# A change to a kernel

A Trainium2 kernel in raw Bass. Each change is traced through the code before it is run; then its result is given, and at the end why.

## The inputs

From the reference program:

~~~python
kernel_name = 'mk_recurrent_d4_jaxref_r8_4d6f2a'
~~~

The reference program's inputs, by name, type and shape:

~~~text
L0_attn_x: float32 [16, 256, 128]
L0_attn_Wq: float32 [128, 512]
L0_attn_Wk: float32 [128, 512]
L0_attn_Wv: float32 [128, 512]
L0_attn_betas: float32 [1, 8, 1, 64]
L0_attn_Wo: float32 [512, 128]
L0_ffn_W_fc: float32 [512, 128]
L0_ffn_ln_w: float32 [512]
L0_ffn_ln_b: float32 [512]
L0_ffn_W_proj: float32 [128, 512]
L1_attn_W_qkv: float32 [128, 384]
L1_attn_b_qkv: float32 [384]
L1_attn_W_proj: float32 [128, 128]
L1_attn_b_proj: float32 [128]
L1_ffn_router_kernel_DE: float32 [128, 8]
L1_ffn_kernel_gating_EDF: float32 [8, 128, 256]
L1_ffn_kernel_up_EDF: float32 [8, 128, 256]
L1_ffn_kernel_down_EFD: float32 [8, 256, 128]
L2_attn_Wq: float32 [128, 128]
L2_attn_bq: float32 [128]
L2_attn_Wk: float32 [128, 128]
L2_attn_bk: float32 [128]
L2_attn_Wv: float32 [128, 128]
L2_attn_bv: float32 [128]
L2_attn_Wo: float32 [128, 128]
L2_attn_bo: float32 [128]
L2_attn_beta: float32 [1]
L2_ffn_wg: float32 [128, 8]
L2_ffn_w1: float32 [8, 128, 512]
L2_ffn_b1: float32 [8, 512]
L2_ffn_w2: float32 [8, 512, 128]
L2_ffn_b2: float32 [8, 128]
L3_attn_in_proj_w: float32 [512, 128]
L3_attn_conv_w: float32 [256, 4]
L3_attn_conv_b: float32 [256]
L3_attn_x_proj_w: float32 [96, 256]
L3_attn_dt_proj_w: float32 [256, 64]
L3_attn_dt_proj_b: float32 [256]
L3_attn_A_log: float32 [256, 16]
L3_attn_D: float32 [256]
L3_attn_out_proj_w: float32 [128, 256]
L3_ffn_Wq: float32 [128, 128]
L3_ffn_bq: float32 [128]
L3_ffn_Wk: float32 [128, 128]
L3_ffn_bk: float32 [128]
L3_ffn_Wv: float32 [128, 128]
L3_ffn_bv: float32 [128]
L3_ffn_Wo: float32 [128, 128]
L3_ffn_bo: float32 [128]
L3_ffn_Wg: float32 [128, 8]
L3_ffn_bg: float32 [8]
L3_ffn_W1: float32 [8, 128, 512]
L3_ffn_b1: float32 [8, 512]
L3_ffn_W2: float32 [8, 512, 128]
L3_ffn_b2: float32 [8, 128]
L3_ffn_g1: float32 [128]
L3_ffn_be1: float32 [128]
L3_ffn_g2: float32 [128]
L3_ffn_be2: float32 [128]
~~~

## The kernel

This version passes the check below. Parts that the changes do not touch are left out, as marked.

~~~python
from contextlib import ExitStack
import concourse.bass as bass
from concourse import mybir
ALU = mybir.AluOpType
ACT = mybir.ActivationFunctionType
AX = mybir.AxisListType.X
F32 = mybir.dt.float32
P = 128
NSEQ, T, D = 16, 256, 128
TILES = T // P
LN_EPS = 1e-5
LAYERS = 4
H0, DK0, SEG = 8, 64, 32
F0 = 512
NCH0 = H0 * DK0 // P
# ... lines 16 to 25 left out
def layer_norm_buffers(nc, ctx, c):
# ... lines 27 to 30 left out
    c.minus_half = ctx.enter_context(nc.sbuf_tensor("minus_half", [P, 8], F32))
# ... lines 32 to 36 left out
    before = nc.snapshot_sems()
# ... lines 38 to 54 left out
def norm_power(nc, c, s, m):
    nc.gpsimd.wait_ge(s.var_ready, m + 1)
    nc.gpsimd.tensor_tensor(c.rstd[:, :], c.var_eps[:, :], c.minus_half[:, 0:TILES], ALU.pow).then_inc(s.rstd_ready, 1)
# ... lines 58 to 62 left out
        done = nc.vector.tensor_scalar(c.xn[:, a, :], c.x[:, 2 * m + a, :], c.meanvar[:, a, 0:1],
                                       c.rstd[:, a:a + 1], ALU.subtract, ALU.mult)
# ... lines 65 to 68 left out
        done = nc.tensor.transpose(bank[:, a * P:(a + 1) * P], c.xn[:, a, :], c.ident[:, :])
# ... lines 70 to 141 left out
def setup(nc, ctx, ctx01, A, c):
    def sb_all(name, shape):
        return ctx.enter_context(nc.sbuf_tensor(name, shape, F32))
    def sb(name, shape):
        return ctx01.enter_context(nc.sbuf_tensor(name, shape, F32))
    layer_norm_buffers(nc, ctx, c)
    c.x = sb_all("x", [P, TILES * (NSEQ + 2), D])
    c.ident = sb_all("ident", [P, P])
    c.iota8 = sb_all("iota8", [P, 8])
    c.row_mask = sb_all("row_mask", [P, GR])
    c.cos1, c.sin1 = (sb_all(name, [P, TILES, 2 * H1 * HD1 // 2]) for name in ("cos1", "sin1"))
    c.w2 = {}
    c.w2_attn = sb_all("l2_attn", [P, 8, D])
    for i, name in enumerate(("Wq", "Wk", "Wv", "Wo", "bq", "bk", "bv", "bo")):
        c.w2[name] = c.w2_attn[:, i, :]
    c.beta = sb_all("beta", [P, 1])
    c.same_head = sb_all("same_head", [P, 3, P])
    c.until = sb_all("until", [P, P])
    c.wg2 = sb_all("wg2", [P, E2])
    c.w12, c.b12 = sb_all("w12", [P, E2, F2]), sb_all("b12", [P, E2, F2 // P])
    c.w22 = sb_all("w22", [P, E2, F2 // P, D])
    c.w2_loaded = ctx.enter_context(nc.semaphore("w2_loaded"))
    c.W2_ALL = 16 * 16
    c.wq0, c.wk0, c.wv0 = sb("wq0", [P, H0 * DK0]), sb("wk0", [P, H0 * DK0]), sb("wv0", [P, H0 * DK0])
    c.wo0 = sb("wo0", [P, NCH0, D])
    c.gate = sb("gate", [P, H0 * DK0])
    c.gate1m = sb("gate1m", [P, H0 * DK0])
    c.lnw0 = sb("lnw0", [P, F0 // P])
    c.lnb0 = sb("lnb0", [P, F0 // P])
    c.wfcT = sb("wfcT", [P, F0])
    c.wprojT = sb("wprojT", [P, F0 // P, D])
    c.head_block = sb("head_block", [P, P])
    c.mem_mask = sb("mem_mask", [P, 3 * P])
    c.causal = sb("causal", [P, 3 * P])
    c.wqkv1, c.bqkv1 = sb("wqkv1", [P, 3 * D]), sb("bqkv1", [P, 3 * D])
    c.wproj1, c.bproj1 = sb("wproj1", [P, D]), sb("bproj1", [P, D])
    c.router1 = sb("router1", [P, E1])
    c.gating1, c.up1 = sb("gating1", [P, E1, F1]), sb("up1", [P, E1, F1])
# ... lines 180 to 308 stand in the diff
            return ctx.enter_context(nc.sbuf_tensor("a0_" + name, shape, F32))
        def sem(name):
            return layer_semaphore(nc, "l0_" + name)
        bank = ctx.enter_context(nc.psum_tensor("l0_bank", [P, 8, 512], F32))
        DEN, MEM, OUT, ROW = 2, 3, 5, 6
        NG = T // SEG
        AG = TILES * H0 // 2
        KF = F0 // P
        WIDE = 3 * P
        xnT = sb("xnT", [P, 2, T])
        qk = sb("qk", [P, NCH0, 2, T])
        low = sb("low", [P, NCH0, 2 * T])
        pos = sb("pos", [P, 2, NCH0, 2, T])
        zsum = sb("zsum", [P, NCH0, NG + 1])
        zcum = sb("zcum", [P, NCH0, NG + 1])
        keep = sb("keep", [P, 2, NG + 1])
        qz = sb("qz", [P, NCH0, T])
        lden = sb("lden", [P, 2, 2 * T])
        rden = sb("rden", [P, 2, T])
        vdot = sb("vdot", [P, 2, TILES, H0 * DK0])
        vmem = sb("vmem", [P, 2, TILES, H0 * DK0])
        top = sb("top", [P, 2, AG])
        shifted = sb("shifted", [P, 2, AG, SEG])
        total = sb("total", [P, AG, 2])
        recip = sb("recip", [P, AG, 2])
        probsT = sb("probsT", [P, 2, AG, P])
        memT = sb("memT", [P, 2, 2, WIDE])
        attT = sb("attT", [P, NCH0, T])
        h = sb("h", [P, TILES, F0])
        hstats = sb("hstats", [P, TILES, 6])
        hmv = sb("hmv", [P, TILES, 2])
        hve, hneg, hrstd, hbias = (sb(k, [P, TILES]) for k in ("hve", "hneg", "hrstd", "hbias"))
# ... lines 341 to 346 stand in the diff
        qk_taken = sem("qk_taken")
        low_exp = sem("low_exp")
        pos_ready = sem("pos_ready")
        qz_ready = sem("qz_ready")
        den_in_psum = sem("den_in_psum")
        ln_done = sem("ln_done")
# ... lines 353 to 368 left out
        hn_ready = sem("hn_ready")
        hT_in_psum = sem("hT_in_psum")
        hT_copied = sem("hT_copied")
        sz_in_psum = sem("sz_in_psum")
        th_ready = sem("th_ready")
# ... lines 374 to 379 stand in the diff
                pe.wait_ge(s.xn_ready, m + 1)
                if later(m):
                    pe.wait_ge(ln_done, 2 * m)
                for a in range(TILES):
                    done = nc.tensor.transpose(bank[:, DEN, a * P:(a + 1) * P], c.xn[:, a, :], c.ident[:, :])
                done.then_inc(s.xnT_in_psum, 1)
            def project_qk(m, par, j):
                if j == 0:
                    pe.wait_ge(xnT_copied, m + 1)
                if j < 2 and later(m):
                    pe.wait_ge(sz_taken, TILES * m + j - 1)
                if j >= 2:
                    pe.wait_ge(qk_taken, NCH0 * m + j - 1)
                cols = slice(j * P, (j + 1) * P)
                nc.tensor.matmul(bank[:, j % 2, 0:T], c.wq0[:, cols], xnT[:, par, :], start=True, stop=True)
                nc.tensor.matmul(bank[:, j % 2, T:2 * T], c.wk0[:, cols], xnT[:, par, :],
                                 start=True, stop=True).then_inc(qk_in_psum, 1)
            def project_v(m, par, a):
                pe.wait_ge(qk_taken, NCH0 * m + 3 + a)
                nc.tensor.matmul(bank[:, a, :], xnT[:, par, a * P:(a + 1) * P], c.wv0[:, :],
                                 start=True, stop=True).then_inc(v_in_psum, 1)
            def denominators(m, half):
                pe.wait_ge(qz_ready, 2 * m + half + 1)
# ... lines 403 to 410 left out
            def own_scores(m):
                pe.wait_ge(qk_taken, NCH0 * m + NCH0)
# ... lines 413 to 426 left out
            def memory_scores(n, par, j):
                pe.wait_ge(posq_ready, 2 * n + j // 2 + 1)
                pe.wait_ge(mem_masked, NCH0 * n + j + 1)
# ... lines 430 to 440 left out
            def heads_out(n, par, j):
# ... lines 442 to 446 left out
                pe.wait_ge(mem_masked, NCH0 * n + j + 2)
                cols = slice(j % 2 * T, j % 2 * T + T)
                for step in range(4):
                    for odd in range(2):
# ... lines 451 to 461 left out
                        done = nc.tensor.matmul(out, left, right, start=(step == 0), stop=(step == 3),
                                                tile_position=(0, DK0 * odd))
                done.then_inc(out_done, 1)
            def turn_hidden(n, a):
                pe.wait_ge(hn_ready, TILES * n + a + 1)
                for j in range(KF):
                    done = nc.tensor.transpose(bank[:, ROW + a, j * P:(j + 1) * P], h[:, a, j * P:(j + 1) * P],
                                               c.ident[:, :])
                done.then_inc(hT_in_psum, 1)
            def project_out(n, a):
# ... lines 472 to 475 left out
                for j in range(KF):
                    nc.tensor.matmul(bank[:, a, 0:D], hT[:, a, j, :], c.wprojT[:, j, :],
                                     start=(j == 0), stop=(j == KF - 1))
                for j in range(NCH0):
                    done = nc.tensor.matmul(bank[:, a, D:2 * D], attT[:, j, a * P:(a + 1) * P], c.wo0[:, j, :],
                                            start=(j == 0), stop=(j == NCH0 - 1))
                done.then_inc(sz_in_psum, 1)
            pe.sem_inc(sz_taken, TILES)
# ... lines 484 to 496 stand in the diff
                for par in range(2):
                    n = 2 * m + par
                    turn_x(n + 1)
                    for a in range(TILES):
                        hidden(n, par, a)
                    memory_scores(n, par, 1)
                    for j in range(NCH0):
                        project_qk(n + 1, 1 - par, j)
# ... lines 505 to 521 left out
        def _(act):
# ... lines 523 to 526 left out
            def copy_qk(m, j):
                act.wait_ge(qk_in_psum, NCH0 * m + j + 1)
# ... lines 529 to 535 left out
            def invert(m, half):
                act.wait_ge(den_in_psum, 2 * m + half + 1)
                v.activation(lden[:, half, :], bank[:, DEN, :], ACT.Ln).then_inc(ln_done, 1)
                v.drain()
                if later(2 * m + half):
                    act.wait_ge(posq_ready, 2 * m + half)
                v.activation(rden[:, :, :].rearrange("p i t -> p (i t)"), lden[:, half, :], ACT.Exp, scale=-1.0).then_inc(rden_ready, 1)
            def exponentials(m):
                for odd in range(2):
# ... lines 545 to 550 stand in the diff
                copy_qk(0, j)
            for half in range(2):
# ... lines 553 to 558 stand in the diff
                    def apply_norm(a):
                        v.activation(h[:, a, :], h[:, a, :], ACT.Identity, bias=hbias[:, a:a + 1],
                                     scale=hrstd[:, a:a + 1]).then_inc(hn_ready, 1)
                    def copy_hT(a):
                        act.wait_ge(hT_in_psum, TILES * n + a + 1)
                        for j in range(KF):
                            done = v.activation(hT[:, a, j, :], bank[:, ROW + a, j * P:(j + 1) * P], ACT.Identity,
                                                bias=c.lnb0[:, j:j + 1], scale=c.lnw0[:, j:j + 1])
                        done.then_inc(hT_copied, 1)
                    def copy_attT(half):
                        act.wait_ge(out_done, NCH0 * n + 2 * half + 2 + NCH0)
                        v.activation(attT[:, 2 * half:2 * half + 2, :].rearrange("p i t -> p (i t)"), bank[:, OUT, :],
# ... lines 571 to 585 left out
                    for half in range(2):
                        invert(n + 1, half)
                    copy_attT(1)
                    exponentials(n + 1)
                    load_gelu_tanh(nc)
                    for a in range(TILES):
                        act.wait_ge(sz_in_psum, TILES * n + a + 1)
# ... lines 593 to 599 stand in the diff
                nc.gpsimd.tensor_tensor(hrstd[:, :], hve[:, :], c.minus_half[:, 0:TILES], ALU.pow)
                nc.gpsimd.drain()
                nc.gpsimd.tensor_tensor(hbias[:, :], hneg[:, :], hrstd[:, :], ALU.mult).then_inc(hrstd_ready, 1)
                norm_power(nc, c, s, n + 2)
        @block.vector
        def _(dve):
            v = nc.vector
            def elu_plus_1(m, par, j):
                dve.wait_ge(low_exp, NCH0 * m + j + 1)
                v.scalar_tensor_tensor(
                    out=pos[:, par, j, :, :].rearrange("p a t -> p (a t)"),
                    in0=qk[:, j, :, :].rearrange("p a t -> p (a t)"), scalar=0.0,
                    in1=low[:, j, :], op0=ALU.max, op1=ALU.add).then_inc(pos_ready, 1)
            def times_z(m, par, half):
                pairs = slice(2 * half, 2 * half + 2)
                v.drain()
                v.tensor_reduce(zsum[:, pairs, 1:], pos[:, par, pairs, 1, :].rearrange("p j (g t) -> p j g t", t=SEG),
                                AX, ALU.add)
                v.drain()
                v.tensor_tensor_scan(zcum[:, pairs, :].rearrange("p j g -> p (j g)"),
                                     keep[:, :, :].rearrange("p j g -> p (j g)"),
                                     zsum[:, pairs, :].rearrange("p j g -> p (j g)"), 0.0, ALU.mult, ALU.add)
                v.drain()
                v.tensor_tensor(qz[:, pairs, :].rearrange("p j (g t) -> p j g t", t=SEG),
                                pos[:, par, pairs, 0, :].rearrange("p j (g t) -> p j g t", t=SEG),
                                zcum[:, pairs, 0:NG].unsqueeze(3).to_broadcast([P, 2, NG, SEG]), ALU.mult)\
                    .then_inc(qz_ready, 1)
            def share_q(m, par, half):
                pairs = slice(2 * half, 2 * half + 2)
                dve.wait_ge(rden_ready, 2 * m + half + 1)
                v.tensor_tensor(pos[:, par, pairs, 0, :], pos[:, par, pairs, 0, :], rden[:, :, :], ALU.mult)\
                    .then_inc(posq_ready, 1)
            def take_v(m, par, a):
                dve.wait_ge(v_in_psum, TILES * m + a + 1)
                if a == 0 and later(m - 1):
                    dve.wait_ge(out_done, NCH0 * m)
                v.tensor_tensor(vdot[:, par, a, :], bank[:, a, :], c.gate1m[:, :], ALU.mult)
                v.tensor_tensor(vmem[:, par, a, :], bank[:, a, :], c.gate[:, :], ALU.mult).then_inc(v_taken, 1)
            def mask_memory(n, j):
                dve.wait_ge(mem_scores, NCH0 * n + j + 1)
                dve.wait_ge(out_done, NCH0 * n + j + NCH0 - 1)
# ... lines 641 to 643 left out
            def shift_scores(m):
                def dots(odd):
                    return bank[:, ROW + odd, 0:AG * SEG].rearrange("p (h k) -> p h k", h=AG)
                for odd in range(2):
                    dve.wait_ge(scores_in_psum, 2 * m + odd + 1)
                    v.tensor_reduce(top[:, odd, :], dots(odd), AX, ALU.max)
                v.drain()
                for odd in range(2):
                    v.tensor_tensor(shifted[:, odd, :, :], dots(odd), bcast(top[:, odd, :], SEG), ALU.subtract)\
                        .then_inc(shifted_ready, 1)
            def divide_probs(m):
                for odd in range(2):
                    dve.wait_ge(exp_ready, 2 * m + odd + 1)
                    v.tensor_reduce(total[:, :, odd], shifted[:, odd, :, :], AX, ALU.add)
# ... lines 658 to 660 left out
                for odd in range(2):
                    v.tensor_tensor(shifted[:, odd, :, :], shifted[:, odd, :, :], bcast(recip[:, :, odd], SEG),
                                    ALU.mult)
                v.drain()
            def turn_probs(odd):
                for g in range(P // SEG):
# ... lines 667 to 688 stand in the diff
            norm_apply(nc, c, s, 1, False)
            divide_probs(0)
            with dve.Fori(0, NSEQ // 2) as m:
                for par in range(2):
                    n = 2 * m + par
# ... lines 694 to 705 left out
                    elu_plus_1(n + 1, 1 - par, 0)
                    elu_plus_1(n + 1, 1 - par, 1)
                    times_z(n + 1, 1 - par, 0)
# ... lines 709 to 733 left out
def layer1(nc, c):
    with ExitStack() as ctx:
        def sb(name, shape, dtype=F32):
            return ctx.enter_context(nc.sbuf_tensor("b1_" + name, shape, dtype))
        def sem(name):
            return layer_semaphore(nc, "l1_" + name)
        bank = ctx.enter_context(nc.psum_tensor("l1_bank", [P, 8, 512], F32))
        WIDE = 3 * P
        KF = F1 // P
# ... lines 743 to 753 left out
        neg = sb("neg", [P, 4, WIDE])
# ... lines 755 to 765 left out
        th = sb("th", [P, 2, KF * T])
# ... lines 767 to 805 left out
        block = ctx.enter_context(nc.Block())
        @block.tensor
        def _(pe):
# ... lines 809 to 954 left out
            pe.wait_ge(c.w1_loaded, c.W1_ALL)
# ... lines 956 to 967 left out
        def _(act):
# ... lines 969 to 990 left out
            def tanh_gate(n, e):
# ... lines 992 to 994 left out
                nc.scalar.activation(th[:, e % 2, :], bank[:, 5, :], ACT.Tanh, scale=0.5).then_inc(th_ready, 1)
# ... lines 996 to 1061 left out
        def _(pool):
            norm_power(nc, c, s, 0)
            with pool.Fori(0, NSEQ - 1) as n:
                norm_power(nc, c, s, n + 1)
        @block.vector
        def _(dve):
# ... lines 1068 to 1097 left out
            def best(m):
                route_best(nc, r, m)
                v.tensor_tensor(diff[:, :], r.best[:, :, 1], r.best[:, :, 0], ALU.subtract).then_inc(diff_ready, 1)
# ... lines 1101 to 1158 left out
            def take_s(n):
                dve.wait_ge(s_in_psum, n + 1)
                v.tensor_tensor(s_out[:, :, :], bank[:, 1:3, WIDE:],
                                c.bproj1[:, :].unsqueeze(1).to_broadcast([P, TILES, D]), ALU.add).then_inc(s_taken, 1)
# ... lines 1163 to 1210 left out
            dve.wait_ge(c.w1_loaded, c.W1_ALL)
# ... lines 1212 to 1227 left out
RT2 = RB2 * TILES
TPB = 256
def l2_memory(nc, ctx, c):
# ... lines 1231 to 1233 left out
    c.b22_loaded = ctx.enter_context(nc.semaphore("b22_loaded"))
    c.gate_all2 = ctx.enter_context(nc.sbuf_tensor("l2_gate_all", [P, NTK], F32))
def l2_attention(nc, c):
    with ExitStack() as ctx:
        def sb(name, shape, dtype=F32):
            return ctx.enter_context(nc.sbuf_tensor("c2_" + name, shape, dtype))
        def sem(name):
            return layer_semaphore(nc, "l2_" + name)
        RB, RT = RB2, RT2
        ROUND = 2 * RB
        assert NSEQ == 2 * ROUND
        turn_bank, lg_bank, cnt_bank, qk_bank, v_bank, att_bank, den_bank, s_bank = (
            ctx.enter_context(nc.psum_tensor(f"l2_{k}_bank", [P, 512], F32))
            for k in ("turn", "lg", "cnt", "qk", "v", "att", "den", "s"))
        ones = sb("ones", [P, T])
# ... lines 1249 to 1264 left out
        most, total, top, recip, place, gate = (sb(k, [P, RT]) for k in ("most", "total", "top", "recip", "place", "gate"))
# ... lines 1266 to 1307 left out
        block = ctx.enter_context(nc.Block())
        @block.sync
        def _(sp):
            sp.dma_start(trash[:, :], c.A["const_trash"]).then_inc(trash_loaded, 16)
            with nc.allow_non_contiguous_dma("columns of small parameters"):
                for dst, src in c.w3_loads:
                    sp.dma_start(dst, src).then_inc(c.w3_loaded, 16)
            sp.dma_start(c.b22[:, :, :], c.A["L2_ffn_b2"].partition_broadcast(P)).then_inc(c.b22_loaded, 16)
        @block.tensor
        def _(pe):
            pe.wait_ge(c.w2_loaded, c.W2_ALL)
# ... lines 1319 to 1341 left out
            def project_qk(m, q):
                pe.wait_ge(xnT_ready, m + 1)
                if later(m):
                    pe.wait_ge(qk_exped, m)
                for i in range(2):
                    done = nc.tensor.matmul(qk_bank[:, i * T:(i + 1) * T], proj[:, i, :], xnT[:, q % 2, :],
                                            start=True, stop=True)
                done.then_inc(qk_in_psum, 1)
# ... lines 1350 to 1399 left out
        def _(act):
            act.wait_ge(c.w2_loaded, c.W2_ALL)
            nc.scalar.activation(c.beta[:, :], c.beta[:, :], ACT.Exp).then_inc(beta_exp, 1)
# ... lines 1403 to 1452 left out
        def _(pool):
# ... lines 1454 to 1463 left out
            pool.wait_ge(c.x2_zeroed, 16)
            nc.gpsimd.drain()
            with pool.Fori(0, NSEQ // ROUND) as m:
                for q in range(ROUND):
                    n, batch = ROUND * m + q, 2 * m + q // RB
                    if q % RB == 0:
                        half = place_col[:, RT * (q // RB):RT * (q // RB + 1)]
# ... lines 1471 to 1491 left out
        def _(dve):
# ... lines 1493 to 1547 left out
            def shift_logits(n):
# ... lines 1549 to 1552 left out
                v.tensor_tensor(logits[:, :, :], rows, bcast(most[:, :], E2), ALU.subtract).then_inc(logits_taken, 1)
# ... lines 1554 to 1570 left out
            def find_slots(batch, half):
# ... lines 1572 to 1593 left out
                v.tensor_copy(slot[:, half, :], where[:, :]).then_inc(slots_ready, 1)
# ... lines 1595 to 1621 left out
            with dve.Fori(0, NSEQ // ROUND) as m:
                for q in range(ROUND):
                    n, batch, half = ROUND * m + q, 2 * m + q // RB, q // RB
                    two, three = (n + k if q + k <= ROUND else ROUND + (q + k) % ROUND for k in (2, 3))
# ... lines 1626 to 1648 left out
def l2_experts(nc, c):
    with ExitStack() as ctx:
        def sb(name, shape, dtype=F32):
            return ctx.enter_context(nc.sbuf_tensor("c2e_" + name, shape, dtype))
        def sem(name):
            return layer_semaphore(nc, "l2e_" + name)
        NT = NSEQ * T // TPB
        KF = F2 // P
# ... lines 1657 to 1689 left out
        block = ctx.enter_context(nc.Block())
# ... lines 1691 to 1693 left out
        def _(sp):
            def rows(dram, t):
                return dram[TPB * t:TPB * (t + 1), :].rearrange("(a p) d -> p a d", p=P)
            for t in range(NT):
                if t >= XB:
                    sp.wait_ge(xgT_in_psum, t - XB + 1)
                    sp.wait_ge(place_ready, t - XB + 1)
                sp.dma_start(xg[:, t % XB, :, :], rows(c.x2_sorted, t)).then_inc(xg_loaded[t % XB], 16)
                if t == XB:
                    for dst, src in zip((in_proj, x_proj, dt_proj, out_proj), c.w3_raw):
                        sp.dma_start(dst[tuple(slice(None) for _ in dst.shape)], src).then_inc(raw_loaded, 16)
            for i in range(2):
                sp.wait_ge(yo_stored[i], 16 * TILES * (NT // 2))
            for g in range(0, NGR, 2):
                sp.dma_start(z[:, g, :, :], group_rows(g)).then_inc(z_loaded[g], 16)
        @block.gpsimd
        def _(pool):
            for t in range(NT):
                pool.wait_ge(place_ready, t + 1)
                pool.wait_ge(yo_ready, t + 1)
                for a in range(TILES):
                    nc.gpsimd.indirect_dma_start(c.y2_rows, bass.IndirectOffsetOnAxis(ap=place[:, t, a:a + 1], axis=0),
                                                 yo[:, t % 2, a, :], None).then_inc(yo_stored[t % 2], 16)
        @block.tensor
        def _(pe):
# ... lines 1719 to 1768 left out
        def _(act):
            for t in range(NT):
                e = t * TPB // CAP2
                if t >= 2:
                    act.wait_ge(y_in_psum, t - 1)
                for k in range(KF):
                    if k % 2 == 0:
                        act.wait_ge(hid_in_psum, 2 * t + k // 2 + 1)
                    done = nc.scalar.activation(hid[:, t % 2, k, :], hid_bank[t % 2][:, k, :], ACT.Gelu_apprx_tanh,
                                                bias=c.b12[:, e, k:k + 1])
                done.then_inc(hid_ready, 1)
            for i in range(2):
                act.wait_ge(yo_stored[i], 16 * TILES * (NT // 2))
            for g in range(1, NGR, 2):
                act.dma_start(z[:, g, :, :], group_rows(g)).then_inc(z_loaded[g], 16)
            for g in range(NGR):
                act.wait_ge(z_loaded[g], 16)
                for i in range(G):
                    t = G * g + i
                    done = nc.scalar.activation(z[:, g, i, :], z[:, g, i, :], ACT.Silu, scale=c.gate_all2[:, t:t + 1])
                done.then_inc(z_ready, 1)
        @block.vector
        def _(dve):
# ... lines 1792 to 1837 left out
def layer3_weights(nc, ctx, A, c):
    def sb(name, shape):
        return ctx.enter_context(nc.sbuf_tensor("w3_" + name, shape, F32))
# ... lines 1841 to 1844 left out
    w.o, w.bo = sb("o", [P, D]), sb("bo", [P, D])
    w.g, w.bg = sb("g", [P, E3]), sb("bg", [P, E3])
    w.w1, w.b1 = sb("w1", [P, E3, F3]), sb("b1", [P, E3, F3 // P])
    w.w2, w.b2 = sb("w2", [P, E3, F3 // P, D]), sb("b2", [E3, D])
# ... lines 1849 to 1854 left out
    c.w3_loaded = ctx.enter_context(nc.semaphore("w3_loaded"))
# ... lines 1856 to 1872 left out
    for dst, name in ((w.bo, "bo"), (w.bg, "bg"), (w.g1, "g1"), (w.be1, "be1"), (w.g2, "g2"), (w.be2, "be2")):
        c.w3_loads.append((dst[:, :], A[f + name].partition_broadcast(P)))
    c.W3_ALL = 16 * len(c.w3_loads)
def layer3(nc, c):
    w = c.w3
    with ExitStack() as ctx:
        def sb(name, shape, dtype=F32):
            return ctx.enter_context(nc.sbuf_tensor("d3_" + name, shape, dtype))
        def sem(name):
            return layer_semaphore(nc, "l3_" + name)
        bank = ctx.enter_context(nc.psum_tensor("l3_bank", [P, 8, 512], F32))
        front, back = bank[:, 4:8, :], bank[:, 0:4, :]
        KF = F3 // P
# ... lines 1886 to 1931 left out
        def carve(name, shape, dtype=F32):
            if dtype != F32:
                return sb(name, shape, dtype)
            lo, size = sum(spare_used), shape[1] * (shape[2] if len(shape) > 2 else 1)
# ... lines 1936 to 2007 left out
        gate_ready = sem("gate_ready")
        th_z_ready = sem("th_z_ready")
        block = ctx.enter_context(nc.Block())
        @block.tensor
        def _(pe):
# ... lines 2013 to 2044 left out
            def turn_heads(i, banks):
                for j in range(NBLK):
                    for a in range(TILES):
                        cols = slice(j % 2 * T + a * P, j % 2 * T + (a + 1) * P)
# ... lines 2049 to 2110 left out
            with pe.Fori(0, NSEQ // 4) as m:
                for q in range(4):
                    n, par = 4 * m + q, q % 2
                    def heads_out(blk):
# ... lines 2115 to 2117 left out
                        cols = T * (blk % 2)
# ... lines 2119 to 2206 left out
        def _(act):
# ... lines 2208 to 2270 left out
            with act.Fori(0, NSEQ // 4) as m:
                for q in range(4):
# ... lines 2273 to 2310 left out
                    act.wait_ge(gate_ready, n + 1)
# ... lines 2312 to 2318 left out
        def _(pool):
# ... lines 2320 to 2366 left out
        def _(sp):
            def load(k, par, row):
                sp.dma_start(bct[:, k, :, :], bc_dram[par, row:row + SG, :].partition_broadcast(P))\
                    .then_inc(bct_loaded[k], 16)
            sp.wait_ge(xdbl_ready, 1)
            sp.dma_start(bc_dram[0], xdbl[RANK:, :]).then_inc(bc_stored, 16)
            sp.wait_ge(bc_stored, 16)
            for k in range(NG):
                load(k, 0, SG * k)
            with sp.Fori(0, NSEQ // 4) as m:
                for q in range(4):
                    n, par = 4 * m + q, q % 2
                    for k in range(NG):
                        sp.wait_ge(bct_read[k], 2 * n + 1)
                        load(k, par, NS + SG * k)
                    sp.wait_ge(xdbl_ready, n + 2)
                    sp.dma_start(bc_dram[1 - par], xdbl[RANK:, :]).then_inc(bc_stored, 16)
                    sp.wait_ge(bc_stored, 16 * n + 32)
                    load(0, 1 - par, 0)
                    for k in range(1, NG):
                        sp.wait_ge(bct_read[k], 2 * n + 2)
                        load(k, 1 - par, SG * k)
            for k in range(NG):
                sp.wait_ge(bct_loaded[k], 16 * (2 * NSEQ + 1))
        @block.vector
        def _(dve):
# ... lines 2393 to 2412 left out
            bq = w.bqkv[:, 0:2, :].rearrange("p i d -> p (i d)")
            bv = w.bqkv[:, 2, :].rearrange("p (h v) -> p h v", v=HD3)
            def take_qkv(m, a):
                dve.wait_ge(qkv_in_psum, TILES * m + a + 1)
                v.tensor_tensor(qkv[:, a, :], bank[:, 6 + a, 0:2 * D], bq, ALU.add)
                v.tensor_tensor(vaug[:, a, :, 0:HD3], bank[:, 6 + a, 2 * D:3 * D].rearrange("p (h v) -> p h v", v=HD3),
                                bv, ALU.add).then_inc(qkv_taken, 1)
            def rotate(a):
                v.drain()
                for i in range(2):
                    part = qkv[:, a, i * D:(i + 1) * D].rearrange("p (h o k) -> p h o k", h=H3, o=2)
                    lo, hi = part[:, :, 0, :], part[:, :, 1, :]
# ... lines 2425 to 2477 left out
            def heads_max(n, blk):
                dve.wait_ge(scores_in_psum, NBLK * n + blk + 1)
                banks = back if blk % 2 else front
                v.tensor_reduce(qk[:, :, 0, GR * blk:GR * (blk + 1), HD3].rearrange("p a h -> p h a"),
                                banks.rearrange("p h (a t) -> p h a t", a=TILES),
                                AX, ALU.max, negate=True).then_inc(max_ready, 1)
# ... lines 2484 to 2503 left out
            with dve.Fori(0, NSEQ // 4) as m:
                for q in range(4):
# ... lines 2506 to 2604 left out
                    inner_apply(rows[:, :, :], w.g2, w.be2, 2 * n + 2).then_inc(gate_ready, 1)
# ... lines 2606 to 2622 left out
def store(nc, c, out):
    with ExitStack() as ctx:
        stored = ctx.enter_context(nc.semaphore("stored"))
        block = ctx.enter_context(nc.Block())
        @block.sync
        def _(sp):
            rows = out.rearrange("b (a p) d -> p (b a) d", p=P)
            sp.dma_start(rows, c.x[:, 0:TILES * NSEQ, :]).then_inc(stored, 16)
            sp.wait_ge(stored, 16)
def program(nc, A, out):
    with ExitStack() as ctx:
        c = Core()
        c.A = A
        c.x2_sorted = nc.dram_tensor("x2_sorted", (TRASH2 + RT2 * P, D + 1), F32, kind="Internal").ap()
        c.y2_rows = nc.dram_tensor("y2_rows", (TRASH2 + P, D), F32, kind="Internal").ap()
# ... lines 2638 to 2651 left out
def shape_constants():
# ... lines 2653 to 2656 left out
    k = {"const_iota8": np.tile(np.arange(8, dtype=f), (P, 1)),
         "const_causal": np.concatenate([tri, np.zeros((P, P), f), tri], 1),
         "const_row_mask": ((i[:, None] // HD1) % GR == np.arange(GR)[None, :]).astype(f)}
# ... lines 2660 to 2668 left out
    k["const_cos1"] = np.tile(np.cos(angle).astype(f), (1, 2 * H1))
    k["const_sin1"] = np.tile(np.sin(angle).astype(f), (1, 2 * H1))
# ... lines 2671 to 2686 left out
~~~

## The check

Each version is built for the chip and then run in the instruction-level simulator with its race detector on. The run must end, and the outputs must be finite and agree with the reference within bounds. A version can fail by a data race, a semaphore race, a deadlock, NaN or inf, wrong values, a read of memory that it has not written, or a refusal by the build. The simulator fills memory that was never written with NaN and refuses most reads of bytes that still belong to an earlier tile.

## Change 1, to the kernel above

~~~diff
--- before.py
+++ after.py
@@ -180,129 +180,7 @@
     c.down1 = sb("down1", [P, E1, F1 // P, D])
     c.w1_loaded = ctx.enter_context(nc.semaphore("w1_loaded"))
     c.W1_ALL = 13 * 16
-    c.x_loaded = ctx.enter_context(nc.semaphore("x_loaded"))
-    c.w0_loaded = ctx.enter_context(nc.semaphore("w0_loaded"))
-    consts_made = ctx.enter_context(nc.semaphore("consts_made"))
-    zeros_made = ctx.enter_context(nc.semaphore("zeros_made"))
     c.x2_zeroed = ctx.enter_context(nc.semaphore("x2_zeroed"))
-    gate_ready = ctx.enter_context(nc.semaphore("gate_ready"))
-    abs_sums = ctx.enter_context(nc.semaphore("abs_sums"))
-    totals = ctx.enter_context(nc.semaphore("totals"))
-    ternary = ctx.enter_context(nc.semaphore("ternary"))
-    turned = ctx.enter_context(nc.semaphore("turned"))
-    out_copied = ctx.enter_context(nc.semaphore("ternary_copied"))
-    with ExitStack() as tmp:
-        wfc = tmp.enter_context(nc.sbuf_tensor("wfc", [P, F0 // P, D], F32))
-        wproj = tmp.enter_context(nc.sbuf_tensor("wproj", [P, F0], F32))
-        ones = tmp.enter_context(nc.sbuf_tensor("ones", [P, P], F32))
-        sums = tmp.enter_context(nc.sbuf_tensor("abs_sum", [P, 2], F32))
-        limit = tmp.enter_context(nc.sbuf_tensor("limit", [P, 4], F32))
-        neg = tmp.enter_context(nc.sbuf_tensor("neg", [P, 2, F0], F32))
-        bank = [tmp.enter_context(nc.psum_tensor(f"setup_bank{i}", [P, 512], F32)) for i in range(3)]
-        block = tmp.enter_context(nc.Block())
-        @block.sync
-        def _(sp):
-            sp.dma_start(wfc[:, :, :], A["L0_ffn_W_fc"].rearrange("(c p) d -> p c d", p=P)).then_inc(c.w0_loaded, 16)
-            sp.dma_start(wproj[:, :], A["L0_ffn_W_proj"]).then_inc(c.w0_loaded, 16)
-            x_rows = A["L0_attn_x"].rearrange("b (a p) d -> p (b a) d", p=P)
-            sp.dma_start(c.x[:, 0:TILES * NSEQ, :], x_rows).then_inc(c.x_loaded, 16)
-            sp.dma_start(c.wq0[:, :], A["L0_attn_Wq"]).then_inc(c.w0_loaded, 16)
-            sp.dma_start(c.wk0[:, :], A["L0_attn_Wk"]).then_inc(c.w0_loaded, 16)
-            sp.dma_start(c.wv0[:, :], A["L0_attn_Wv"]).then_inc(c.w0_loaded, 16)
-            sp.dma_start(c.wo0[:, :, :], A["L0_attn_Wo"].rearrange("(c p) d -> p c d", p=P)).then_inc(c.w0_loaded, 16)
-            for dst, src in (
-                    (c.iota8[:, :], A["const_iota8"]), (c.causal[:, :], A["const_causal"]),
-                    (c.row_mask[:, :], A["const_row_mask"]),
-                    (c.cos1[:, :, :], A["const_cos1"].rearrange("(a p) k -> p a k", p=P)),
-                    (c.sin1[:, :, :], A["const_sin1"].rearrange("(a p) k -> p a k", p=P)),
-                    (c.wqkv1[:, :], A["L1_attn_W_qkv"]), (c.bqkv1[:, :], A["L1_attn_b_qkv"].partition_broadcast(P)),
-                    (c.wproj1[:, :], A["L1_attn_W_proj"]), (c.bproj1[:, :], A["L1_attn_b_proj"].partition_broadcast(P)),
-                    (c.router1[:, :], A["L1_ffn_router_kernel_DE"]),
-                    (c.gating1[:, :, :], A["L1_ffn_kernel_gating_EDF"].rearrange("e d f -> d e f")),
-                    (c.up1[:, :, :], A["L1_ffn_kernel_up_EDF"].rearrange("e d f -> d e f")),
-                    (c.down1[:, :, :, :], A["L1_ffn_kernel_down_EFD"].rearrange("e (k p) d -> p e k d", p=P))):
-                sp.dma_start(dst, src).then_inc(c.w1_loaded, 16)
-            for name in ("Wq", "Wk", "Wv", "Wo"):
-                sp.dma_start(c.w2[name][:, :], A["L2_attn_" + name]).then_inc(c.w2_loaded, 16)
-            for name in ("bq", "bk", "bv", "bo"):
-                sp.dma_start(c.w2[name][:, :], A["L2_attn_" + name].partition_broadcast(P)).then_inc(c.w2_loaded, 16)
-            for dst, src in (
-                    (c.beta[:, :], A["L2_attn_beta"].partition_broadcast(P)),
-                    (c.same_head[:, :, :], A["const_same_head"]), (c.until[:, :], A["const_until"]),
-                    (c.wg2[:, :], A["L2_ffn_wg"]),
-                    (c.w12[:, :, :], A["L2_ffn_w1"].rearrange("e d f -> d e f")),
-                    (c.b12[:, :, :], A["L2_ffn_b1"].rearrange("e (k p) -> p e k", p=P)),
-                    (c.w22[:, :, :, :], A["L2_ffn_w2"].rearrange("e (k p) d -> p e k d", p=P))):
-                with nc.allow_non_contiguous_dma("the columns of b1 are small"):
-                    sp.dma_start(dst, src).then_inc(c.w2_loaded, 16)
-            sp.wait_ge(zeros_made, 1)
-            zeros = c.x[:, TILES * NSEQ:TILES * NSEQ + 2, :].rearrange("p a d -> p (a d)")
-            sp.dma_start(c.x2_sorted.rearrange("(t p) d -> p t d", p=P),
-                         zeros[:, 0:D + 1].unsqueeze(1).to_broadcast([P, TILES * NSEQ + RT2, D + 1])).then_inc(c.x2_zeroed, 16)
-            sp.dma_start(c.y2_rows.rearrange("(t p) d -> p t d", p=P),
-                         zeros[:, 0:D].unsqueeze(1).to_broadcast([P, TILES * NSEQ + 1, D])).then_inc(c.w2_loaded, 16)
-        @block.scalar
-        def _(act):
-            betas = A["L0_attn_betas"].rearrange("a h b v -> (a b) (h v)")
-            act.dma_start(c.gate[:, :], betas[0].partition_broadcast(P)).then_inc(gate_ready, 16)
-            with nc.allow_non_contiguous_dma("two small columns"):
-                act.dma_start(c.lnw0[:, :], A["L0_ffn_ln_w"].rearrange("(c p) -> p c", p=P)).then_inc(c.w0_loaded, 16)
-                act.dma_start(c.lnb0[:, :], A["L0_ffn_ln_b"].rearrange("(c p) -> p c", p=P)).then_inc(c.w0_loaded, 16)
-            act.wait_ge(gate_ready, 16)
-            nc.scalar.activation(c.gate[:, :], c.gate[:, :], ACT.Sigmoid).then_inc(gate_ready, 1)
-        @block.gpsimd
-        def _(pool):
-            nc.gpsimd.memset(c.minus_half[:, :], -0.5)
-            nc.gpsimd.memset(c.x[:, TILES * NSEQ:, :], 0.0)
-            nc.gpsimd.memset(c.ident[:, :], 0.0)
-            nc.gpsimd.memset(c.head_block[:, :], 0.0)
-            nc.gpsimd.memset(c.mem_mask[:, :], 1.0)
-            nc.gpsimd.drain().then_inc(zeros_made, 1)
-            nc.gpsimd.affine_select(out=c.ident[:, :], in_=c.ident[:, :], compare_op=ALU.not_equal, fill=1.0,
-                                    base=0, pattern=[[-1, P]], channel_multiplier=1)
-            for lo, hi in ((0, 2 * P), (2 * P, 3 * P)):
-                seg = c.mem_mask[:, lo:hi].rearrange("p (a r) -> p a r", r=SEG)
-                nc.gpsimd.affine_select(out=seg, in_=seg, compare_op=ALU.is_gt, fill=0.0, base=0,
-                                        pattern=[[SEG, (hi - lo) // SEG], [0, SEG]], channel_multiplier=-1)
-            nc.gpsimd.memset(c.head_block[0:DK0, 0:DK0], 1.0)
-            nc.gpsimd.drain()
-            nc.gpsimd.memset(c.head_block[DK0:P, DK0:P], 1.0).then_inc(consts_made, 1)
-        @block.vector
-        def _(dve):
-            nc.vector.memset(ones[:, :], 1.0)
-            dve.wait_ge(c.w0_loaded, 16 * 8)
-            nc.vector.tensor_reduce(sums[:, 0:1], wfc[:, :, :], mybir.AxisListType.XY, ALU.add,
-                                    apply_absolute_value=True)
-            nc.vector.tensor_reduce(sums[:, 1:2], wproj[:, :], AX, ALU.add,
-                                    apply_absolute_value=True).then_inc(abs_sums, 1)
-            dve.wait_ge(totals, 1)
-            nc.vector.tensor_scalar(limit[:, 2:4], bank[2][:, 0:2], 1.0 / (F0 * D), 1e-6, ALU.mult, ALU.add)
-            nc.vector.drain()
-            nc.vector.tensor_scalar(limit[:, 0:2], limit[:, 2:4], 0.5, None, ALU.mult)
-            nc.vector.tensor_scalar(limit[:, 2:4], limit[:, 2:4], -0.5, None, ALU.mult)
-            nc.vector.drain()
-            for i, w in enumerate((wfc[:, :, :].rearrange("p c d -> p (c d)"), wproj[:, :])):
-                nc.vector.tensor_scalar(neg[:, i, :], w, limit[:, 2 + i:3 + i], None, ALU.is_lt)
-            nc.vector.drain()
-            for i, w in enumerate((wfc[:, :, :].rearrange("p c d -> p (c d)"), wproj[:, :])):
-                done = nc.vector.scalar_tensor_tensor(out=w, in0=w, scalar=limit[:, i:i + 1], in1=neg[:, i, :],
-                                                      op0=ALU.is_gt, op1=ALU.subtract)
-            done.then_inc(ternary, 1)
-            dve.wait_ge(gate_ready, 17)
-            nc.vector.tensor_scalar(c.gate1m[:, :], c.gate[:, :], -1.0, 1.0, ALU.mult, ALU.add)
-            dve.wait_ge(turned, 1)
-            nc.vector.tensor_copy(c.wfcT[:, :], bank[0][:, :])
-            nc.vector.tensor_copy(c.wprojT[:, :, :].rearrange("p c d -> p (c d)"), bank[1][:, :]).then_inc(out_copied, 1)
-        @block.tensor
-        def _(pe):
-            pe.wait_ge(consts_made, 1)
-            pe.wait_ge(abs_sums, 1)
-            nc.tensor.matmul(bank[2][:, 0:2], ones[:, :], sums[:, :], start=True, stop=True).then_inc(totals, 1)
-            pe.wait_ge(ternary, 1)
-            for j in range(F0 // P):
-                nc.tensor.transpose(bank[0][:, j * P:(j + 1) * P], wfc[:, j, :], c.ident[:, :])
-                done = nc.tensor.transpose(bank[1][:, j * P:(j + 1) * P], wproj[:, j * P:(j + 1) * P], c.ident[:, :])
-            done.then_inc(turned, 1)
 def layer0(nc, c):
     with ExitStack() as ctx:
         def sb(name, shape):
@@ -341,6 +219,24 @@
         hT = sb("hT", [P, TILES, KF, P])
         th = sb("th", [P, TILES, D])
         u = sb("u", [P, TILES, D])
+        raw_fc, raw_proj = hT[:, 0, :, :], hT[:, 1, :, :].rearrange("p k d -> p (k d)")
+        ones, below = th[:, 0, :], h
+        abs_sum, limit = sb("abs_sum", [P, 2]), sb("limit", [P, 4])
+        x_first = sem("x_first_loaded")
+        x_loaded = sem("x_loaded")
+        ff_loaded = sem("ff_loaded")
+        qk_loaded = sem("qk_loaded")
+        vo_loaded = sem("vo_loaded")
+        ln_loaded = sem("ln_loaded")
+        zeros_made = sem("zeros_made")
+        consts_made = sem("consts_made")
+        gate_ready = sem("gate_ready")
+        abs_sums = sem("abs_sums")
+        totals = sem("totals")
+        ternary = sem("ternary")
+        ternary_turned = sem("ternary_turned")
+        ternary_copied = sem("ternary_copied")
+        probs_zeroed = sem("probs_zeroed")
         s = NormSems(sem, "n")
         xnT_copied = sem("xnT_copied")
         qk_in_psum = sem("qk_in_psum")
@@ -374,6 +270,48 @@
         pe_step = sem("pe_step")
         sz_taken = sem("sz_taken")
         block = ctx.enter_context(nc.Block())
+        @block.sync
+        def _(sp):
+            A = c.A
+            x_rows = A["L0_attn_x"].rearrange("b (a p) d -> p (b a) d", p=P)
+            early = 2 * TILES
+            sp.dma_start(c.x[:, 0:early, :], x_rows[:, 0:early, :]).then_inc(x_first, 16)
+            sp.dma_start(c.wq0[:, :], A["L0_attn_Wq"]).then_inc(qk_loaded, 16)
+            sp.dma_start(c.wk0[:, :], A["L0_attn_Wk"]).then_inc(qk_loaded, 16)
+            sp.dma_start(c.wv0[:, :], A["L0_attn_Wv"]).then_inc(vo_loaded, 16)
+            sp.dma_start(c.wo0[:, :, :], A["L0_attn_Wo"].rearrange("(c p) d -> p c d", p=P)).then_inc(vo_loaded, 16)
+            sp.dma_start(c.x[:, early:TILES * NSEQ, :], x_rows[:, early:, :]).then_inc(x_loaded, 16)
+            for dst, src in (
+                    (c.iota8[:, :], A["const_iota8"]), (c.causal[:, :], A["const_causal"]),
+                    (c.row_mask[:, :], A["const_row_mask"]),
+                    (c.cos1[:, :, :], A["const_cos1"].rearrange("(a p) k -> p a k", p=P)),
+                    (c.sin1[:, :, :], A["const_sin1"].rearrange("(a p) k -> p a k", p=P)),
+                    (c.wqkv1[:, :], A["L1_attn_W_qkv"]), (c.bqkv1[:, :], A["L1_attn_b_qkv"].partition_broadcast(P)),
+                    (c.wproj1[:, :], A["L1_attn_W_proj"]), (c.bproj1[:, :], A["L1_attn_b_proj"].partition_broadcast(P)),
+                    (c.router1[:, :], A["L1_ffn_router_kernel_DE"]),
+                    (c.gating1[:, :, :], A["L1_ffn_kernel_gating_EDF"].rearrange("e d f -> d e f")),
+                    (c.up1[:, :, :], A["L1_ffn_kernel_up_EDF"].rearrange("e d f -> d e f")),
+                    (c.down1[:, :, :, :], A["L1_ffn_kernel_down_EFD"].rearrange("e (k p) d -> p e k d", p=P))):
+                sp.dma_start(dst, src).then_inc(c.w1_loaded, 16)
+            for name in ("Wq", "Wk", "Wv", "Wo"):
+                sp.dma_start(c.w2[name][:, :], A["L2_attn_" + name]).then_inc(c.w2_loaded, 16)
+            for name in ("bq", "bk", "bv", "bo"):
+                sp.dma_start(c.w2[name][:, :], A["L2_attn_" + name].partition_broadcast(P)).then_inc(c.w2_loaded, 16)
+            for dst, src in (
+                    (c.beta[:, :], A["L2_attn_beta"].partition_broadcast(P)),
+                    (c.same_head[:, :, :], A["const_same_head"]), (c.until[:, :], A["const_until"]),
+                    (c.wg2[:, :], A["L2_ffn_wg"]),
+                    (c.w12[:, :, :], A["L2_ffn_w1"].rearrange("e d f -> d e f")),
+                    (c.b12[:, :, :], A["L2_ffn_b1"].rearrange("e (k p) -> p e k", p=P)),
+                    (c.w22[:, :, :, :], A["L2_ffn_w2"].rearrange("e (k p) d -> p e k d", p=P))):
+                with nc.allow_non_contiguous_dma("the columns of b1 are small"):
+                    sp.dma_start(dst, src).then_inc(c.w2_loaded, 16)
+            sp.wait_ge(zeros_made, 1)
+            zeros = c.x[:, TILES * NSEQ:TILES * NSEQ + 2, :].rearrange("p a d -> p (a d)")
+            sp.dma_start(c.x2_sorted.rearrange("(t p) d -> p t d", p=P),
+                         zeros[:, 0:D + 1].unsqueeze(1).to_broadcast([P, TILES * NSEQ + RT2, D + 1])).then_inc(c.x2_zeroed, 16)
+            sp.dma_start(c.y2_rows.rearrange("(t p) d -> p t d", p=P),
+                         zeros[:, 0:D].unsqueeze(1).to_broadcast([P, TILES * NSEQ + 1, D])).then_inc(c.w2_loaded, 16)
         @block.tensor
         def _(pe):
             def turn_x(m):
@@ -484,13 +422,26 @@
             pe.sem_inc(out_done, NCH0)
             pe.sem_inc(mem_masked, 1)
             pe.sem_inc(attT_copied, 1)
+            pe.wait_ge(consts_made, 1)
             turn_x(0)
-            for j in range(NCH0):
+            pe.wait_ge(qk_loaded, 16 * 2)
+            project_qk(0, 0, 0)
+            pe.wait_ge(abs_sums, 1)
+            nc.tensor.matmul(bank[:, OUT, 0:2], ones, abs_sum[:, :], start=True, stop=True).then_inc(totals, 1)
+            for j in range(1, NCH0):
                 project_qk(0, 0, j)
+            pe.wait_ge(ternary, 1)
+            for j in range(KF):
+                cols = slice(j * P, (j + 1) * P)
+                nc.tensor.transpose(bank[:, MEM, cols], raw_fc[:, j, :], c.ident[:, :])
+                done = nc.tensor.transpose(bank[:, MEM + 1, cols], raw_proj[:, cols], c.ident[:, :])
+            done.then_inc(ternary_turned, 1)
             for half in range(2):
                 denominators(0, half)
+            pe.wait_ge(vo_loaded, 16 * 2)
             for a in range(TILES):
                 project_v(0, 0, a)
+            pe.wait_ge(ternary_copied, 1)
             memory_scores(0, 0, 0)
             own_scores(0)
             with pe.Fori(0, NSEQ // 2) as m:
@@ -545,6 +496,15 @@
                     act.wait_ge(shifted_ready, 2 * m + odd + 1)
                     rows = shifted[:, odd, :, :].rearrange("p h k -> p (h k)")
                     v.activation(rows, rows, ACT.Exp, scale=DK0 ** -0.5).then_inc(exp_ready, 1)
+            betas = c.A["L0_attn_betas"].rearrange("a h b v -> (a b) (h v)")
+            act.dma_start(c.gate[:, :], betas[0].partition_broadcast(P)).then_inc(gate_ready, 16)
+            act.dma_start(raw_fc, c.A["L0_ffn_W_fc"].rearrange("(c p) d -> p c d", p=P)).then_inc(ff_loaded, 16)
+            act.dma_start(raw_proj, c.A["L0_ffn_W_proj"]).then_inc(ff_loaded, 16)
+            with nc.allow_non_contiguous_dma("two small columns"):
+                act.dma_start(c.lnw0[:, :], c.A["L0_ffn_ln_w"].rearrange("(c p) -> p c", p=P)).then_inc(ln_loaded, 16)
+                act.dma_start(c.lnb0[:, :], c.A["L0_ffn_ln_b"].rearrange("(c p) -> p c", p=P)).then_inc(ln_loaded, 16)
+            act.wait_ge(gate_ready, 16)
+            v.activation(c.gate[:, :], c.gate[:, :], ACT.Sigmoid).then_inc(gate_ready, 1)
             load_exp_ln(nc)
             copy_xnT(0, 0)
             for j in range(NCH0):
@@ -553,6 +513,7 @@
                 invert(0, half)
             exponentials(0)
             load_gelu_tanh(nc)
+            act.wait_ge(ln_loaded, 16 * 2)
             with act.Fori(0, NSEQ // 2) as m:
                 for par in range(2):
                     n = 2 * m + par
@@ -593,7 +554,25 @@
                         v.activation(th[:, a, :], bank[:, a, 0:D], ACT.Tanh, scale=0.5).then_inc(th_ready, 1)
         @block.gpsimd
         def _(pool):
+            nc.gpsimd.memset(c.minus_half[:, :], -0.5)
+            nc.gpsimd.memset(c.x[:, TILES * NSEQ:, :], 0.0)
+            nc.gpsimd.memset(c.ident[:, :], 0.0)
+            nc.gpsimd.memset(c.head_block[:, :], 0.0)
+            nc.gpsimd.memset(c.mem_mask[:, :], 1.0)
+            nc.gpsimd.drain().then_inc(zeros_made, 1)
+            nc.gpsimd.affine_select(out=c.ident[:, :], in_=c.ident[:, :], compare_op=ALU.not_equal, fill=1.0,
+                                    base=0, pattern=[[-1, P]], channel_multiplier=1)
+            for lo, hi in ((0, 2 * P), (2 * P, 3 * P)):
+                seg = c.mem_mask[:, lo:hi].rearrange("p (a r) -> p a r", r=SEG)
+                nc.gpsimd.affine_select(out=seg, in_=seg, compare_op=ALU.is_gt, fill=0.0, base=0,
+                                        pattern=[[SEG, (hi - lo) // SEG], [0, SEG]], channel_multiplier=-1)
+            nc.gpsimd.memset(c.head_block[0:DK0, 0:DK0], 1.0)
+            nc.gpsimd.drain()
+            nc.gpsimd.memset(c.head_block[DK0:P, DK0:P], 1.0)
+            nc.gpsimd.drain().then_inc(consts_made, 1)
             norm_power(nc, c, s, 0)
+            nc.gpsimd.memset(probsT[:, :, :, :].rearrange("p o g k -> p (o g k)"), 0.0)
+            nc.gpsimd.drain().then_inc(probs_zeroed, 1)
             norm_power(nc, c, s, 1)
             with pool.Fori(0, NSEQ) as n:
                 pool.wait_ge(hvar_ready, n + 1)
@@ -667,22 +646,56 @@
                     rows = slice(g * SEG, (g + 1) * SEG)
                     done = v.transpose(probsT[rows, odd, :, rows], shifted[rows, odd, :, :])
                 return done
-            v.memset(probsT[:, :, :, :].rearrange("p o g k -> p (o g k)"), 0.0)
+            raw = (raw_fc.rearrange("p c d -> p (c d)"), raw_proj)
+            def ternary_limits():
+                dve.wait_ge(ff_loaded, 16 * 2)
+                v.tensor_reduce(abs_sum[:, 0:1], raw[0], AX, ALU.add, apply_absolute_value=True)
+                v.tensor_reduce(abs_sum[:, 1:2], raw[1], AX, ALU.add, apply_absolute_value=True).then_inc(abs_sums, 1)
+                dve.wait_ge(totals, 1)
+                v.tensor_scalar(limit[:, 2:4], bank[:, OUT, 0:2], 1.0 / (F0 * D), 1e-6, ALU.mult, ALU.add)
+                v.drain()
+                v.tensor_scalar(limit[:, 0:2], limit[:, 2:4], 0.5, None, ALU.mult)
+                v.tensor_scalar(limit[:, 2:4], limit[:, 2:4], -0.5, None, ALU.mult)
+                v.drain()
+                for i in range(2):
+                    v.tensor_scalar(below[:, i, :], raw[i], limit[:, 2 + i:3 + i], None, ALU.is_lt)
+            def ternary_values():
+                v.drain()
+                for i in range(2):
+                    done = v.scalar_tensor_tensor(out=raw[i], in0=raw[i], scalar=limit[:, i:i + 1], in1=below[:, i, :],
+                                                  op0=ALU.is_gt, op1=ALU.subtract)
+                done.then_inc(ternary, 1)
+                dve.wait_ge(gate_ready, 17)
+                v.tensor_scalar(c.gate1m[:, :], c.gate[:, :], -1.0, 1.0, ALU.mult, ALU.add)
+            def take_ternary():
+                dve.wait_ge(ternary_turned, 1)
+                v.tensor_copy(c.wfcT[:, :], bank[:, MEM, :])
+                v.tensor_copy(c.wprojT[:, :, :].rearrange("p c d -> p (c d)"), bank[:, MEM + 1, :])\
+                    .then_inc(ternary_copied, 1)
+            v.memset(ones, 1.0)
             v.memset(zsum[:, :, 0:1], 1.0 / DK0)
             v.memset(keep[:, :, :], 1.0)
             v.drain()
             v.memset(keep[:, :, 0:1], 0.0)
-            dve.wait_ge(c.x_loaded, 16)
+            dve.wait_ge(x_first, 16)
             norm_stats(nc, c, s, 0)
             norm_apply(nc, c, s, 0, True)
-            for half in range(2):
-                for i in range(2):
-                    elu_plus_1(0, 0, 2 * half + i)
-                times_z(0, 0, half)
-            for half in range(2):
-                share_q(0, 0, half)
+            ternary_limits()
+            elu_plus_1(0, 0, 0)
+            ternary_values()
+            elu_plus_1(0, 0, 1)
+            times_z(0, 0, 0)
+            for i in range(2):
+                elu_plus_1(0, 0, 2 + i)
+            times_z(0, 0, 1)
+            share_q(0, 0, 0)
+            take_ternary()
+            share_q(0, 0, 1)
             for a in range(TILES):
                 take_v(0, 0, a)
+            dve.wait_ge(consts_made, 1)
+            dve.wait_ge(x_loaded, 16)
+            dve.wait_ge(probs_zeroed, 1)
             mask_memory(0, 0)
             norm_stats(nc, c, s, 1)
             shift_scores(0)
~~~

### Trace

1. Hunks in order.
 - setup() loses its whole Block, its temporaries (`wfc`, `wproj`, `ones`, `sums`, `limit`, `neg`, three PSUM banks) and all its semaphores but `c.x2_zeroed`, `c.w1_loaded` and `c.w2_loaded`.
 - layer0 gains the aliases `raw_fc`/`raw_proj` (in hT), `ones` (th[:, 0]) and `below` (h), new `abs_sum` and `limit`, and 15 semaphores.
 - A sync block carries the loads, with x split at 4 tiles.
 - PE gets the totals matmul (bank 5) and eight transposes (banks 3 and 4).
 - ACT gets DMAs for gate, raw weights and ln columns, and the Sigmoid.
 - Pool gets the constants and the probsT memset.
 - DVE gets the ternary steps and a new prologue order.

2. Names and shapes. hT is [P, 2, 4, 128], so `raw_fc` is [P, 4, 128] and `raw_proj` is [P, 512], equal to the old temporaries. h is [P, 2, 512], so `below[:, i, :]` matches `neg`. th[:, 0, :] is [P, 128], matching the old `ones`. The aliased tensors are created above, hT and th in the context lines just above. `c.A = A` stands in program(), before layer0. `totals` (semaphore) and `total` (buffer) are different names. New SBUF is 8 + 16 bytes a partition before any padding, so growth is small.

3. Load counts.
 - x: `early` = 4, tiles 0..3 on `x_first`, 4..31 on `x_loaded`; x_rows merges b and a at one stride because T = 2P.
 - `qk_loaded`, `vo_loaded`, `ff_loaded` and `ln_loaded` each get two DMAs and each wait is for 32, the full count, which the Trainium skill's DMA page requires before data may be taken as landed.
 - w1 has 13 loads against `13 * 16`. w2 has 4 + 4 + 7 + 1 = 16 against `16 * 16`.

4. Are loaded operands read too early? PE waits `qk_loaded` before project_qk(0,0,0) and `vo_loaded` before project_v, hence before wo0 is used. ACT waits `ln_loaded` before the loop that holds copy_hT. DVE waits `x_first` before norm_stats 0 (tiles 0, 1) and `x_loaded` before norm_stats 1. The gate is waited at 16 by ACT, and at 17 by DVE before gate1m and take_v; 17 needs both the DMA and the Sigmoid. Covered.

5. Pool constants. The zero memsets end in `drain().then_inc(zeros_made, 1)`, and the sync DMA of the x tail waits for that. The affine_selects and block memsets follow; a final drain raises `consts_made`. PE waits it before turn_x(0), its first use of ident, and so before head_block. DVE waits it before mask_memory(0, 0), the first use of mem_mask. minus_half is read by Pool after the drains. The x tail is read when the loop normalizes sequences 16 and 17, also after that DVE wait. The read has an order.

6. probsT. Its memset moved to Pool, between norm_power 0 and 1. Could it wipe DVE transposes? The drain raises `probs_zeroed`, and DVE waits it before mask_memory, while turn_probs runs later under divide_probs(0). Pool reaches the memset once norm_stats 0 has raised var_ready, and DVE's wait does not stand before that. norm_power 1 follows, and norm_stats 1 comes after DVE's wait. No circle.

7. Trip through the prologue for a deadlock.
 - DVE normalizes 0, with Pool's rstd. PE transposes x, ACT copies xnT, PE does project_qk j=0.
 - DVE reduces raw, `abs_sums` = 1. PE issues the totals matmul, `totals` = 1. DVE makes limits and below.
 - DVE elu j=0 needs `low_exp` 1, from ACT's copy_qk(0,0), whose input PE gave before the totals matmul.
 - PE j=1 has no wait shown; j=2 needs qk_taken 1, j=3 needs 2, both from ACT's copies. The middle of copy_qk is left out; no changed line adds a wait there.
 - DVE ternary_values raises `ternary`, then waits gate 17, already produced by ACT before copy_xnT.
 - PE transposes raw, raises `ternary_turned`, then denominators(0,0) on qz_ready 1, from times_z half 0; half 1 on qz_ready 2.
 - ACT invert 0 gives rden_ready 1. DVE share_q 0 gives posq_ready 1, which ACT's invert 1 waits for if later(1) holds.
 - DVE take_ternary waits only for PE's earlier transposes; then share_q 1, then take_v after project_v.
 - PE's wait for `ternary_copied` is met without memory_scores.
 Every wait points back to an instruction already reachable.

8. PSUM banks. Bank 5: PE writes, DVE reads limit after `totals`; PE's next write there is heads_out, after PE has waited `ternary`, raised later on DVE. Banks 3 and 4: transposes precede `ternary_turned`, DVE copies both, and PE waits `ternary_copied` before memory_scores. Meanwhile PE writes banks 2, 0 and 1 only. The PSUM page counts a collision by bank and quadrant, so the overlap is between different banks. Bank 2 holds turn_x(0), then denominators only after qz_ready, which depends on ACT's copy of xnT.

9. Aliases reused in the loop. Can h be overwritten while `below` is read? hidden(0) is issued by PE after its `ternary` wait, and any evacuation into h follows that PE work. hT: ACT's copy_hT waits hT_in_psum, incremented by PE later than the raw transposes; the DMA's landing is behind `ff_loaded`, on which DVE and so PE depend. th: the Tanh waits sz_in_psum, later than the totals matmul on PE. wfcT and wprojT are written before `ternary_copied`, which PE awaits before the loop.

10. DVE neighbours. `ones` is memset and drained ahead of `abs_sums`. limit is written and read with drains between; below is drained at the start of ternary_values. gate1m is read in take_v after times_z drains. keep and zsum are drained long before the scan. These close same-engine read-after-write, which the VectorE page warns a bare sequence does not.

11. Removed waits: the w0 and x waits have replacements above, and the setup Block's closing order is replaced for each constant. layer_semaphore's body and copy_xnT are left out. The riskiest access is the transposed raw weights in banks 3 and 4 against memory_scores, closed by `pe.wait_ge(ternary_copied, 1)`. No fault was met; the forecast is a pass.

Verdict before the run: it passes the check (chance of passing: 87 in 100).

### Result

The version passed the check. It also gave the right result on a Trainium2 chip.

## Why change 1 passed

A near version failed with a semaphore race:

~~~text
SemaphoreRace: SP (I-57) increments semaphore 103:l0_x_loaded from 16 to 32 and is not ordered after DVE (I-959)'s wait for it >= 16, which can be met by SP (I-52) (incremented it to 16) and also by this update: on hardware the wait may pass after either.
~~~

From that version to this one:

~~~diff
--- before.py
+++ after.py
@@ -223,4 +223,5 @@
         ones, below = th[:, 0, :], h
         abs_sum, limit = sb("abs_sum", [P, 2]), sb("limit", [P, 4])
+        x_first = sem("x_first_loaded")
         x_loaded = sem("x_loaded")
         ff_loaded = sem("ff_loaded")
@@ -275,5 +276,5 @@
             x_rows = A["L0_attn_x"].rearrange("b (a p) d -> p (b a) d", p=P)
             early = 2 * TILES
-            sp.dma_start(c.x[:, 0:early, :], x_rows[:, 0:early, :]).then_inc(x_loaded, 16)
+            sp.dma_start(c.x[:, 0:early, :], x_rows[:, 0:early, :]).then_inc(x_first, 16)
             sp.dma_start(c.wq0[:, :], A["L0_attn_Wq"]).then_inc(qk_loaded, 16)
             sp.dma_start(c.wk0[:, :], A["L0_attn_Wk"]).then_inc(qk_loaded, 16)
@@ -568,7 +569,9 @@
             nc.gpsimd.memset(c.head_block[0:DK0, 0:DK0], 1.0)
             nc.gpsimd.drain()
-            nc.gpsimd.memset(c.head_block[DK0:P, DK0:P], 1.0).then_inc(consts_made, 1)
+            nc.gpsimd.memset(c.head_block[DK0:P, DK0:P], 1.0)
+            nc.gpsimd.drain().then_inc(consts_made, 1)
             norm_power(nc, c, s, 0)
-            nc.gpsimd.memset(probsT[:, :, :, :].rearrange("p o g k -> p (o g k)"), 0.0).then_inc(probs_zeroed, 1)
+            nc.gpsimd.memset(probsT[:, :, :, :].rearrange("p o g k -> p (o g k)"), 0.0)
+            nc.gpsimd.drain().then_inc(probs_zeroed, 1)
             norm_power(nc, c, s, 1)
             with pool.Fori(0, NSEQ) as n:
@@ -675,5 +678,5 @@
             v.drain()
             v.memset(keep[:, :, 0:1], 0.0)
-            dve.wait_ge(x_loaded, 16)
+            dve.wait_ge(x_first, 16)
             norm_stats(nc, c, s, 0)
             norm_apply(nc, c, s, 0, True)
@@ -692,5 +695,5 @@
                 take_v(0, 0, a)
             dve.wait_ge(consts_made, 1)
-            dve.wait_ge(x_loaded, 32)
+            dve.wait_ge(x_loaded, 16)
             dve.wait_ge(probs_zeroed, 1)
             mask_memory(0, 0)
~~~

The easiest place to break was the split load of `c.x`. The sync queue issues tiles 0 to 3 first and tiles 4 to 31 later, and DVE must start `norm_stats(nc, c, s, 0)` on the first part alone. The line that keeps this right is `.then_inc(x_first, 16)` on the early DMA, met by `dve.wait_ge(x_first, 16)`. The late DMA alone raises `x_loaded`, met by `dve.wait_ge(x_loaded, 16)` before `norm_stats(nc, c, s, 1)`.

In the near version both DMAs raised `x_loaded`, and DVE waited for 16 and later for 32. The message names this: SP (I-57) takes `l0_x_loaded` from 16 to 32, nothing orders it after DVE (I-959)'s wait for 16, and that wait can be met by either increment. The Trainium skill's DMA page gives the chip's reason: engines finish independently, so two DMAs in flight on one semaphore can fill a count before the first has landed.

The same diff adds drains that carry `consts_made` and `probs_zeroed`. The message does not touch them. In the near version a `nc.gpsimd.drain()` already stood before the last `head_block` memset, which then raised `consts_made` itself; nothing shown tells whether the added drains were needed.

The trace in hindsight. The forecast was right. Steps 3 and 4 decided it: `x_first` and `x_loaded` each receive one DMA of 16, and each is waited for at 16, the full count. They had the two semaphores and the place of each wait right, without writing out the count of 16, but the trace did not name the split as the riskiest access; step 11 chose banks 3 and 4 instead.

Step 9 holds for `h`, and the reason can be given in full: `ternary_values` reads `below` and only then raises `ternary`, which PE awaits before its loop.

Step 7 rested on the left-out middle of `copy_qk`, and step 11 set `layer_semaphore` and `copy_xnT` aside as left out. The pass settles the doubt about a deadlock in the prologue.

To carry over. When one load is split into two DMAs so that work can start on the first part, check that each part raises its own semaphore and that every wait asks for the full count of that part alone, or, if the parts share a semaphore, that the later part's increment is ordered after the wait for the first part or after the increments which that wait counted.
